# A change to a kernel

A Trainium2 kernel in Tile for eight cores. Each change is traced through the code before it is run; then its result is given, and at the end why.

## The inputs

From the reference program:

~~~python
kernel_name = 'mk_adaln_d1_jaxref_r4_0b277d'
~~~

The reference program's inputs, by name, type and shape, before any split over the cores:

~~~text
L0_attn_x: bfloat16 [2, 2048, 256]
L0_attn_W_q: bfloat16 [256, 256]
L0_attn_b_q: bfloat16 [256]
L0_attn_W_k: bfloat16 [256, 256]
L0_attn_b_k: bfloat16 [256]
L0_attn_W_v: bfloat16 [256, 256]
L0_attn_b_v: bfloat16 [256]
L0_attn_W_o: bfloat16 [256, 256]
L0_attn_b_o: bfloat16 [256]
L0_attn_W_s: bfloat16 [256, 256]
L0_ffn_router_w: bfloat16 [256, 8]
L0_ffn_router_b: bfloat16 [8]
L0_ffn_w1: bfloat16 [8, 256, 1024]
L0_ffn_b1: bfloat16 [8, 1024]
L0_ffn_w2: bfloat16 [8, 1024, 256]
L0_ffn_b2: bfloat16 [8, 256]
L0_c: bfloat16 [2, 256]
L0_wmod: bfloat16 [256, 1536]
~~~

## The kernel

This version passes the check below.

~~~python
import concourse.bass as bass
import concourse.tile as tile
from concourse import mybir
from concourse.masks import make_identity
from concourse.kernels.custom_comms.mesh import tile_mesh_alltoall_device, tile_mesh_allgather_device
BF = mybir.dt.bfloat16
HF = mybir.dt.float16
F32 = mybir.dt.float32
I32 = mybir.dt.int32
U32 = mybir.dt.uint32
A = mybir.AluOpType
ACT = mybir.ActivationFunctionType
X = mybir.AxisListType.X
GRP = [list(range(8))]
CENTER = 4.0
OFF = 2.0
NS = 1024
WARM = 14
FORCE = 0.5
def input_shard_spec():
    hd = ("core_b", "hbm")
    return {
        "L0_attn_W_s": (None, hd),
        "L0_attn_W_k": (None, hd),
        "L0_attn_W_v": (None, hd),
        "L0_attn_b_k": (hd,),
    }
def kernel(tc, ins, outs):
    nc = tc.nc
    out = outs[0]
    ins = {k: v[tuple(slice(None) for _ in v.shape)] for k, v in ins.items()}
    x = ins["L0_attn_x"]
    pid = nc.partition_id()
    bat = pid // 4
    st = tc.sbuf_pool(name="static", bufs=1)
    with st as st, nc.allow_non_contiguous_dma("small strided loads"), nc.allow_low_precision("bf16 compute"):
        body(tc, nc, ins, out, x, pid, bat, st)
def body(tc, nc, ins, out, x, pid, bat, st):
    V, S, G, T, SP = nc.vector, nc.scalar, nc.gpsimd, nc.tensor, nc.sync
    def tl(shape, dt, name):
        return st.tile(shape, dt, name=name)
    xx = tl([128, 4, 8, 256], HF, "xx")
    x_sb = xx[:, 0:2, :, :].rearrange("p a b d -> p (a b d)").bitcast(BF).rearrange("p (j i d) -> p j i d", j=4, i=4)
    xb = x[bass.ds(bat, 1), :, :].rearrange("o (p jj i) d -> (o p) jj i d", p=128, jj=4)
    warm = tl([128, 512], HF, "warm")
    V.memset(warm[:], 0.0)
    for i in range(2):
        SP.dma_start(out=x_sb[:, :, i, :], in_=xb[:, :, i, :])
    cTb = tl([128, 2, 1], BF, "cTb")
    S.dma_start(out=cTb[:, :, 0], in_=ins["L0_c"][bass.ds(bat, 1), :].rearrange("b (kt k) -> k (b kt)", k=128))
    cT = tl([128, 2, 2], BF, "cT")
    wmod = tl([128, 2, 1536], BF, "wmod")
    wmr = ins["L0_wmod"].rearrange("(kt k) n -> k kt n", k=128)
    SP.dma_start(out=wmod[:, :, 0:512], in_=wmr[:, :, 0:512])
    wq = tl([128, 2, 256], BF, "wq")
    SP.dma_start(out=wq[:], in_=ins["L0_attn_W_q"].rearrange("(kt k) n -> k kt n", k=128))
    ws = tl([128, 2, 64], BF, "ws")
    S.dma_start(out=ws[:], in_=ins["L0_attn_W_s"].rearrange("(kt k) n -> k kt n", k=128))
    wk = tl([128, 2, 64], BF, "wk")
    G.dma_start(out=wk[:], in_=ins["L0_attn_W_k"].rearrange("(kt k) n -> k kt n", k=128))
    wv = tl([128, 2, 64], BF, "wv")
    SP.dma_start(out=wv[:], in_=ins["L0_attn_W_v"].rearrange("(kt k) n -> k kt n", k=128))
    bkr = tl([1, 64], BF, "bkr")
    SP.dma_start(out=bkr[:], in_=ins["L0_attn_b_k"].unsqueeze(0))
    bq = tl([128, 2], BF, "bq")
    SP.dma_start(out=bq[:], in_=ins["L0_attn_b_q"].rearrange("(kt k) -> k kt", k=128))
    SP.dma_start(out=x_sb[:, :, 2, :], in_=xb[:, :, 2, :])
    SP.dma_start(out=x_sb[:, :, 3, :], in_=xb[:, :, 3, :])
    SP.dma_start(out=cT[:].rearrange("k b t -> k (b t)"), in_=ins["L0_c"].rearrange("b (kt k) -> k (b kt)", k=128))
    ET = mybir.EngineType
    manual = tc.manual_schedule(engines={ET.PE, ET.Activation, ET.DVE, ET.Pool})
    manual.__enter__()
    identf = tl([128, 128], F32, "identf")
    make_identity(nc, identf[:])
    identb = tl([128, 128], BF, "identb")
    G.tensor_copy(out=identb[:], in_=identf[:])
    identh = tl([128, 128], HF, "identh")
    G.tensor_copy(out=identh[:], in_=identf[:])
    maskA = tl([128, 128], F32, "maskA")
    maskB = tl([128, 4], F32, "maskB")
    onesS = tl([128, 4], HF, "onesS")
    wsx = tl([128, 2, 4, 32], HF, "wsx")
    wkv = tl([128, 2, 192], HF, "wkv")
    brow = tl([1, 4, 32], HF, "brow")
    sh = tl([128, 4, 4, 32], HF, "sh")
    one1 = tl([1, 1], HF, "one1")
    Vx = tl([128, 16, 4, 32], HF, "Vx")
    ones_row = tl([1, 512], HF, "ones_row")
    onesf = tl([128, 128], F32, "onesf")
    mhalf = tl([128, 1], F32, "mhalf")
    V.memset(wsx[:], 0.0)
    V.memset(wkv[:, :, 0:128], 0.0)
    V.memset(mhalf[:], -0.5)
    V.memset(brow[:], 0.0)
    V.memset(one1[:], 1.0)
    V.memset(Vx[:], 1.0)
    V.memset(sh[:], 0.0)
    V.memset(onesf[:], 1.0)
    for t in (maskA, maskB, onesS):
        V.memset(t[:], 0.0)
    for h in range(4):
        r = slice(32 * h, 32 * h + 16)
        G.memset(maskA[r, 32 * h:32 * h + 16], 1.0 / NS)
        G.memset(maskB[r, h:h + 1], 1.0)
        G.memset(onesS[r, h:h + 1], 1.0)
    pi = tl([128, 1], I32, "pi")
    G.iota(pi[:], [[0, 1]], base=0, channel_multiplier=1)
    pm = tl([128, 1], I32, "pm")
    e16 = tl([128, 1], F32, "e16")
    epsb = tl([128, 1], F32, "epsb")
    V.memset(epsb[:], 1e-5)
    hT = tl([128, 2, 4, 512], HF, "hT")
    QT0 = tl([128, 4, 512], HF, "QT0")
    QT = tl([128, 4, 512], HF, "QT")
    KT = tl([128, 4, 512], HF, "KT")
    Kx = tl([128, 8, 128], HF, "Kx")
    Mb = tl([128, 128], HF, "Mb")
    kb8 = tl([128, 8], HF, "kb8")
    outn = tl([128, 4, 8, 64], HF, "outn")
    recv = tl([128, 4, 8, 64], HF, "recv")
    modr = tl([128, 1024], F32, "modr")
    x1 = tl([128, 4, 256], F32, "x1")
    def silu(dst, src, shape, nm):
        e = tl(shape, F32, nm + "_e")
        S.activation(out=e[:], in_=src, func=ACT.Exp, scale=-1.0)
        V.tensor_scalar(out=e[:], in0=e[:], scalar1=1.0, scalar2=None, op0=A.add)
        V.reciprocal(out=e[:], in_=e[:])
        V.tensor_tensor(out=dst, in0=src, in1=e[:], op=A.mult)
    ap = tc.alloc_tile_pool(name="ap", bufs=1, space=bass.MemoryType.PSUM)
    asb = tc.alloc_tile_pool(name="asb", bufs=2)
    def ps2(name):
        return ap.tile([128, 2, 512], F32, name=name, tag="s", bufs=3)
    mp = [ap, 1]
    def misc(shape, dt, name):
        return mp[0].tile(shape, dt, name=name, tag="misc", bufs=mp[1])
    def accb(shape, dt, name):
        return ap.tile(shape, dt, name=name, tag="acc", bufs=1)
    pw = misc([128, 512], F32, "pw")
    def keep_warm(n):
        for _ in range(n):
            T.matmul(pw[:], lhsT=warm[:, 0:128], rhs=warm[:], start=True, stop=True)
    scb = tl([128, 2, 1], HF, "scb")
    sc2 = tl([128, 2, 2], HF, "sc2")
    sacol = tl([128, 4], F32, "sacol")
    mv = tl([128, 4, 4, 2], F32, "mv")
    rstd = tl([128, 4, 4], F32, "rstd")
    xn = xx[:, 2:4, :, :].rearrange("p a (c b) d -> p (a c) b d", c=2)
    nmr = tl([128, 4, 4], F32, "nmr")
    def bn(i):
        st6 = asb.tile([128, 4, 6], F32, name="st6")
        for jj in range(4):
            V.bn_stats(out=st6[:, jj, :], in_=x_sb[:, jj, i, :])
        for jj in range(4):
            V.bn_aggr(out=mv[:, i, jj, :], in_=st6[:, jj, :])
    def nrsqrt(y, v, shape, nm, iters):
        t = asb.tile(shape, F32, name=nm + "t", tag=nm + "t")
        V.tensor_scalar(out=t[:].bitcast(I32), in0=v.bitcast(I32), scalar1=1, scalar2=None, op0=A.logical_shift_right)
        V.tensor_scalar(out=y.bitcast(I32), in0=t[:].bitcast(I32), scalar1=-1.0, scalar2=1597463007.0, op0=A.mult, op1=A.add)
        for _ in range(iters):
            V.scalar_tensor_tensor(out=t[:], in0=v, scalar=0.5, in1=y, op0=A.mult, op1=A.mult)
            V.tensor_tensor(out=t[:], in0=t[:], in1=y, op=A.mult)
            V.scalar_tensor_tensor(out=y, in0=t[:], scalar=-1.5, in1=y, op0=A.add, op1=A.mult)
    def rst(i):
        if i == 0:
            S.activation(out=rstd[:, i:i + 2, :], in_=mv[:, i:i + 2, :, 1], func=ACT.Sqrt, bias=epsb[:])
            V.reciprocal(out=rstd[:, i:i + 2, :], in_=rstd[:, i:i + 2, :])
        else:
            ve = asb.tile([128, 2, 4], F32, name="ve4")
            V.tensor_scalar(out=ve[:], in0=mv[:, i:i + 2, :, 1], scalar1=1e-5, scalar2=None, op0=A.add)
            nrsqrt(rstd[:, i:i + 2, :], ve[:], [128, 2, 4], "ln1", 2)
        V.scalar_tensor_tensor(out=nmr[:, i:i + 2, :], in0=mv[:, i:i + 2, :, 0], scalar=-1.0, in1=rstd[:, i:i + 2, :], op0=A.mult, op1=A.mult)
    def xnorm(i, split):
        for jj in range(4):
            if split and jj % 2 and 2 * i + jj < 5:
                S.activation(out=xn[:, i, jj, :], in_=x_sb[:, jj, i, :], func=ACT.Identity, scale=rstd[:, i, jj:jj + 1], bias=nmr[:, i, jj:jj + 1])
            else:
                (V if split or i == 2 and jj % 2 else G).tensor_scalar(out=xn[:, i, jj, :], in0=x_sb[:, jj, i, :], scalar1=mv[:, i, jj, 0:1], scalar2=rstd[:, i, jj:jj + 1], op0=A.subtract, op1=A.mult)
    def htrans(i):
        pt = ps2("pt")
        ptb = pt[:].rearrange("p a b -> p (a b)").bitcast(HF).rearrange("p (a b) -> p a b", a=2)[:, :, 0:512]
        for kt in range(2):
            for jj in range(4):
                T.transpose(ptb[:, kt, jj * 128:(jj + 1) * 128], xn[:, i, jj, kt * 128:(kt + 1) * 128], identh[:])
        return ptb
    def hevac(i, ptb):
        if i == 0:
            V.tensor_scalar(out=hT[:, 0, i, :], in0=ptb[:, 0, :], scalar1=sacol[:, 2:3], scalar2=sacol[:, 0:1], op0=A.mult, op1=A.add)
        else:
            S.activation(out=hT[:, 0, i, :], in_=ptb[:, 0, :], func=ACT.Identity, scale=sacol[:, 2:3], bias=sacol[:, 0:1])
        V.tensor_scalar(out=hT[:, 1, i, :], in0=ptb[:, 1, :], scalar1=sacol[:, 3:4], scalar2=sacol[:, 1:2], op0=A.mult, op1=A.add)
    def qproj(i, pq, eng):
        for kt in range(2):
            T.matmul(pq, lhsT=wqx[:, kt, :], rhs=hT[:, kt, i, :], start=kt == 0, stop=kt == 1)
        qo = QT0[:, i, :].rearrange("p (s j q) -> p j s q", s=8, j=4)
        pqv = pq.rearrange("p (j s q) -> p j s q", s=8, j=4)
        if eng is S:
            S.activation(out=qo, in_=pqv, func=ACT.Identity, bias=bqc[:])
        else:
            V.tensor_scalar(out=qo, in0=pqv, scalar1=bqc[:], scalar2=None, op0=A.add)
    def kproj(i, pk):
        for kt in range(2):
            T.matmul(pk, lhsT=wkv[:, kt, 0:128], rhs=hT[:, kt, i, :], start=kt == 0, stop=kt == 1)
        S.activation(out=KT[:, i, :], in_=pk, func=ACT.Identity, bias=bkc[:])
    def vmm(i):
        pv = ps2("pv")
        pvv = pv[:].rearrange("p a (b c) -> p (a b) c", b=2)
        for jj in range(4):
            for kt in range(2):
                T.matmul(pvv[:, jj, 0:192], lhsT=hT[:, kt, i, jj * 128:(jj + 1) * 128], rhs=wkv[:, kt, :], start=kt == 0, stop=kt == 1)
        return pvv
    def kxevac(i, pvv):
        V.tensor_copy(out=Kx[:, 4 * i:4 * i + 4, :], in_=pvv[:, :, 0:128])
    def vxevac(i, pvv):
        S.copy(out=Vx[:, 4 * i:4 * i + 4, :, 0:16], in_=pvv[:, :, 128:192].rearrange("p t (h d) -> p t h d", h=4))
    def qshift(i, getp):
        pz = getp([128, 512], F32, "pz")
        T.matmul(pz[:], lhsT=Mb[:], rhs=QT0[:, i, :], start=True, stop=True)
        P = asb.tile([128, 512], HF, name="P")
        V.scalar_tensor_tensor(out=P[:], in0=pz[:], scalar=1.0 / 64, in1=QT0[:, i, :], op0=A.mult, op1=A.mult)
        yield
        pe2 = getp([128, 4, 16], F32, "pe2")
        for qt in range(4):
            T.matmul(pe2[:, qt, 0:4], lhsT=P[:, qt * 128:(qt + 1) * 128], rhs=onesS[:], start=True, stop=True)
            T.matmul(pe2[:, qt, 4:12], lhsT=QT0[:, i, qt * 128:(qt + 1) * 128], rhs=kb8[:], start=True, stop=True)
        m16 = asb.tile([128, 4, 8], F32, name="m16")
        V.tensor_copy(out=m16[:], in_=pe2[:, :, 4:12])
        va = asb.tile([128, 4, 4], F32, name="va")
        V.tensor_tensor(out=va[:], in0=m16[:, :, 0:4], in1=m16[:, :, 0:4], op=A.mult)
        V.scalar_tensor_tensor(out=va[:], in0=pe2[:, :, 0:4], scalar=64.0, in1=va[:], op0=A.mult, op1=A.subtract)
        V.tensor_scalar(out=va[:], in0=va[:], scalar1=1e-12, scalar2=1e30, op0=A.max, op1=A.min)
        y = asb.tile([128, 4, 4], F32, name="y_")
        if i == 0:
            S.activation(out=y[:], in_=va[:], func=ACT.Sqrt)
        else:
            nrsqrt(y[:], va[:], [128, 4, 4], "sd", 1)
        V.scalar_tensor_tensor(out=m16[:, :, 0:4], in0=m16[:, :, 0:4], scalar=-OFF, in1=m16[:, :, 4:8], op0=A.add, op1=A.add)
        if i == 0:
            V.scalar_tensor_tensor(out=sh[:, :, :, 16], in0=y[:], scalar=-CENTER, in1=m16[:, :, 0:4], op0=A.mult, op1=A.subtract)
        else:
            V.scalar_tensor_tensor(out=y[:], in0=y[:], scalar=CENTER, in1=va[:], op0=A.mult, op1=A.mult)
            V.tensor_tensor(out=sh[:, :, :, 16], in0=y[:], in1=m16[:, :, 0:4], op=A.subtract)
        yield
        yield
        psh = getp([128, 512], F32, "psh")
        for qt in range(4):
            T.matmul(psh[:, qt * 128:(qt + 1) * 128], lhsT=sh[:, qt, :, :].rearrange("p h c -> p (h c)"), rhs=identh[:], start=True, stop=True)
        V.tensor_tensor(out=QT[:, i, :], in0=psh[:], in1=QT0[:, i, :], op=A.add)
    wqT = tl([128, 2, 256], HF, "wqT")
    wqx = tl([128, 2, 128], HF, "wqx")
    bqc = tl([128, 1], F32, "bqc")
    bkc = tl([128, 1], F32, "bkc")
    wsf = [wsx[:, ct, :, :].rearrange("p h d -> p (h d)") for ct in range(2)]
    if True:
        keep_warm(WARM)
        bn(0)
        silu(scb[:], cTb[:], [128, 2, 1], "sb1")
        S.activation(out=nmr[0:1, 3, 0:1], in_=epsb[0:1, :], func=ACT.Sqrt)
        bn(1)
        V.tensor_copy(out=wsx[:, :, :, 0:16], in_=ws[:].rearrange("p k (h d) -> p k h d", h=4))
        ptr = ps2("ptr")
        ptrb = ptr[:].rearrange("p a b -> p (a b)").bitcast(BF)[:, 0:512].rearrange("p (a b) -> p a b", a=2)
        for kt in range(2):
            for mt in range(2):
                T.transpose(ptrb[:, mt, kt * 128:(kt + 1) * 128], wq[:, kt, mt * 128:(mt + 1) * 128], identb[:])
        S.copy(out=wqT[:], in_=ptrb)
        psm = accb([128, 4], F32, "psm")
        for m in range(4):
            for kt in range(2):
                T.matmul(psm[:, m:m + 1], lhsT=wmod[:, kt, m * 128:(m + 1) * 128], rhs=scb[:, kt, :], start=kt == 0, stop=kt == 1)
        rst(0)
        keep_warm(13)
        xnorm(0, True)
        xnorm(1, True)
        ptb0 = htrans(0)
        V.tensor_copy(out=wkv[:, :, 0:128].rearrange("p k (h d) -> p k h d", h=4)[:, :, :, 0:16],
                      in_=wk[:].rearrange("p k (h d) -> p k h d", h=4))
        V.tensor_copy(out=wkv[:, :, 128:192], in_=wv[:])
        V.tensor_copy(out=brow[:, :, 0:16], in_=bkr[:].rearrange("p (h d) -> p h d", h=4))
        V.tensor_scalar(out=pm[:], in0=pi[:], scalar1=31, scalar2=None, op0=A.bitwise_and)
        V.tensor_scalar(out=e16[:], in0=pm[:], scalar1=16.0, scalar2=None, op0=A.is_equal)
        V.tensor_copy(out=sacol[:, 0:2], in_=psm[:, 0:2])
        V.tensor_scalar(out=sacol[:, 2:4], in0=psm[:, 2:4], scalar1=1.0, scalar2=None, op0=A.add)
        hevac(0, ptb0)
        ptb1 = htrans(1)
        hevac(1, ptb1)
        pv0 = vmm(0)
        kxevac(0, pv0)
        pv1 = vmm(1)
        S.copy(out=Kx[:, 4:8, :], in_=pv1[:, :, 0:128])
        psw = accb([128, 2, 256], F32, "psw")
        for rt in range(2):
            for ct in range(2):
                T.matmul(psw[:, 0, rt * 128:(rt + 1) * 128], lhsT=wqT[:, ct, rt * 128:(rt + 1) * 128], rhs=wsf[ct], start=ct == 0, stop=ct == 1)
        for ct in range(2):
            T.matmul(psw[:, 1, 0:1], lhsT=wsf[ct], rhs=bq[:, ct:ct + 1], start=ct == 0, stop=ct == 1)
        T.matmul(psw[:, 1, 1:2], lhsT=brow[:].rearrange("p h d -> p (h d)"), rhs=one1[:], start=True, stop=True)
        S.mul(out=wqx[:], in_=psw[:, 0, :].rearrange("p (a b) -> p a b", a=2), mul=0.25)
        S.mul(out=bqc[:], in_=psw[:, 1, 0:1], mul=0.25)
        V.tensor_tensor(out=bkc[:], in0=psw[:, 1, 1:2], in1=e16[:], op=A.add)
        V.tensor_scalar(out=kb8[:, 4:8], in0=maskB[:], scalar1=psw[:, 1, 1:2], scalar2=None, op0=A.mult)
        p0 = ps2("p0")
        qproj(0, p0[:, 0, :], S)
        vxevac(0, pv0)
        vxevac(1, pv1)
        nt = NS // 128
        pm2 = accb([128, 512], F32, "pm2")
        for t in range(nt):
            T.matmul(pm2[:, 0:128], lhsT=Kx[:, t, :], rhs=Kx[:, t, :], start=t == 0, stop=t == nt - 1)
        for t in range(nt):
            T.matmul(pm2[:, 128:129], lhsT=Kx[:, t, :], rhs=Vx[:, t, 0, 16:17], start=t == 0, stop=t == nt - 1)
        V.tensor_tensor(out=Mb[:], in0=pm2[:, 0:128], in1=maskA[:], op=A.mult)
        V.tensor_scalar(out=kb8[:, 0:4], in0=maskB[:], scalar1=pm2[:, 128:129], scalar2=1.0 / NS, op0=A.mult, op1=A.mult)
        kproj(0, p0[:, 1, :])
        p1 = ps2("p1")
        g0 = qshift(0, lambda sh_, dt, nm: accb(sh_, dt, nm))
        next(g0)
        kproj(1, p1[:, 0, :])
        for _ in g0:
            pass
        silu(sc2[:], cT[:], [128, 2, 2], "sb2")
        bn(2)
        bn(3)
        rst(2)
        xnorm(2, False)
        xnorm(3, False)
    manual.__exit__(None, None, None)
    def kvfill(i):
        pt = misc([128, 2, 512], HF, "ptf")
        for jj in range(4):
            for kt in range(2):
                T.transpose(pt[:, kt, jj * 128:(jj + 1) * 128], xn[:, i, jj, kt * 128:(kt + 1) * 128], identh[:])
        for kt in range(2):
            V.tensor_scalar(out=hT[:, kt, i, :], in0=pt[:, kt, :], scalar1=sacol[:, 2 + kt:3 + kt], scalar2=sacol[:, kt:kt + 1], op0=A.mult, op1=A.add)
        yield
        pk = misc([128, 512], F32, "pkf")
        for kt in range(2):
            T.matmul(pk[:], lhsT=wkv[:, kt, 0:128], rhs=hT[:, kt, i, :], start=kt == 0, stop=kt == 1)
        V.tensor_scalar(out=KT[:, i, :], in0=pk[:], scalar1=bkc[:], scalar2=None, op0=A.add)
        yield
        pv = misc([128, 4, 64], F32, "pvf")
        for jj in range(4):
            for kt in range(2):
                T.matmul(pv[:, jj, :], lhsT=hT[:, kt, i, jj * 128:(jj + 1) * 128], rhs=wkv[:, kt, 128:192], start=kt == 0, stop=kt == 1)
        V.tensor_copy(out=Vx[:, 4 * i:4 * i + 4, :, 0:16], in_=pv[:].rearrange("p t (h d) -> p t h d", h=4))
        yield
    SP.dma_start(out=wmod[:, :, 512:1536], in_=wmr[:, :, 512:1536])
    xresb = tl([128, 4, 256], BF, "xresb")
    for b in range(2):
        xo = x[b, :, :].rearrange("(s pp jj i) d -> s jj pp i d", s=8, pp=16, jj=4)
        for jj in range(4):
            SP.dma_start(out=xresb[64 * b + 16 * jj:64 * b + 16 * jj + 16, :, :],
                         in_=xo[bass.ds(pid, 1), jj, :, :, :].rearrange("o pp i d -> (o pp) i d"))
    wo = tl([128, 4, 256], BF, "wo")
    G.memset(wo[:], 0.0)
    for h in range(4):
        SP.dma_start(out=wo[32 * h:32 * h + 16, :, :], in_=ins["L0_attn_W_o"].rearrange("(g h d) n -> h d g n", g=4, h=4)[h, :, :, :])
    won = tl([128, 2, 256], BF, "won")
    SP.dma_start(out=won[:], in_=ins["L0_attn_W_o"].rearrange("(kt k) n -> k kt n", k=128))
    bvc = tl([128, 2], BF, "bvc")
    SP.dma_start(out=bvc[:], in_=ins["L0_attn_b_v"].rearrange("(kt k) -> k kt", k=128))
    bor = tl([1, 256], BF, "bor")
    SP.dma_start(out=bor[:], in_=ins["L0_attn_b_o"].unsqueeze(0))
    rw = tl([128, 2, 8], BF, "rw")
    SP.dma_start(out=rw[:], in_=ins["L0_ffn_router_w"].rearrange("(kt k) e -> k kt e", k=128))
    rwf = tl([128, 2, 8], F32, "rwf")
    rb = tl([1, 8], BF, "rb")
    SP.dma_start(out=rb[:], in_=ins["L0_ffn_router_b"].unsqueeze(0))
    rbf = tl([1, 8], F32, "rbf")
    G.tensor_copy(out=rwf[:], in_=rw[:])
    G.tensor_copy(out=rbf[:], in_=rb[:])
    b1r = tl([64, 128], BF, "b1r")
    SP.dma_start(out=b1r[:], in_=ins["L0_ffn_b1"].rearrange("e (m k) -> (e m) k", k=128))
    b2 = tl([128, 8, 256], BF, "b2")
    SP.dma_start(out=b2[:], in_=ins["L0_ffn_b2"].unsqueeze(0).to_broadcast([128, 8, 256]))
    w1 = tl([128, 8, 2, 1024], BF, "w1")
    w2 = tl([128, 8, 8, 256], BF, "w2")
    for e in range(8):
        SP.dma_start(out=w1[:, e, :, :], in_=ins["L0_ffn_w1"][e, :, :].rearrange("(kt k) f -> k kt f", k=128))
        SP.dma_start(out=w2[:, e, :, :], in_=ins["L0_ffn_w2"][e, :, :].rearrange("(kt k) f -> k kt f", k=128))
    b1 = tl([128, 64], F32, "b1")
    sco = tl([128, 4, 8], F32, "sco")
    sTx = tl([128, 4, 128], F32, "sTx")
    sc = tl([128, 4, 128], F32, "sc")
    h2 = tl([128, 4, 256], HF, "h2")
    mc = tl([128, 4, 8], HF, "mc")
    off = tl([128, 4, 8], F32, "off")
    posm = tl([128, 4, 8], HF, "posm")
    oh = hT[:].rearrange("p k i (c t) -> p (k i c) t", c=4).rearrange("p (i e) t -> p i e t", i=4)
    ohT = xx[:, 0:2, :, :].rearrange("p a b d -> p (a b d)").rearrange("p (e i t) -> p e i t", e=8, i=4)
    xg = xx[:, 2, :, :].rearrange("p b d -> p (b d)").rearrange("p (k e t) -> p k e t", k=2, e=8)
    y = xx[:, 3, :, :]
    thrc8 = tl([128, 8], F32, "thrc8")
    def modstage():
        yield
        scx = tl([128, 2, 2, 64], HF, "scx")
        for b in range(2):
            for kt in range(2):
                V.tensor_copy(out=scx[:, kt, b, :], in_=sc2[:, b, kt:kt + 1].to_broadcast([128, 64]))
        for n in range(1, 3):
            pmd = misc([128, 512], F32, "pmd")
            for kt in range(2):
                T.matmul(pmd[:], lhsT=scx[:, kt, :, :].rearrange("p b t -> p (b t)"), rhs=wmod[:, kt, n * 512:(n + 1) * 512], start=kt == 0, stop=kt == 1)
            V.tensor_copy(out=modr[:, (n - 1) * 512:n * 512], in_=pmd[:])
            yield
        sg = tl([128, 256], F32, "sg")
        for idx in (0, 3):
            g = modr[:, idx * 256:(idx + 1) * 256]
            V.tensor_scalar(out=sg[:], in0=g, scalar1=0.0, scalar2=2.0, op0=A.is_ge, op1=A.mult)
            V.scalar_tensor_tensor(out=g, in0=g, scalar=-1.0, in1=g, op0=A.mult, op1=A.max)
            V.tensor_scalar(out=g, in0=g, scalar1=0.25, scalar2=None, op0=A.max)
            V.scalar_tensor_tensor(out=g, in0=sg[:], scalar=-1.0, in1=g, op0=A.add, op1=A.mult)
        V.tensor_scalar(out=modr[:, 512:768], in0=modr[:, 512:768], scalar1=1.0, scalar2=None, op0=A.add)
        pb = misc([128, 256], F32, "pb")
        for kt in range(2):
            T.matmul(pb[0:1, :], lhsT=bvc[:, kt:kt + 1], rhs=won[:, kt, :], start=kt == 0, stop=kt == 1)
        bo2 = tl([1, 256], BF, "bo2")
        V.tensor_tensor(out=bo2[:], in0=pb[0:1, :], in1=bor[:], op=A.add)
        SP.dma_start(out=wo[16:17, 0, :], in_=bo2[:])
        yield
    def routergen():
        pcol = misc([128, 2, 2, 2], F32, "pcol")
        for w, c0 in ((0, 768), (1, 1024)):
            for k2 in range(2):
                for kt in range(2):
                    T.matmul(pcol[:, w, k2, :], lhsT=wmod[:, kt, c0 + k2 * 128:c0 + k2 * 128 + 128], rhs=sc2[:, :, kt], start=kt == 0, stop=kt == 1)
        sbc = tl([128, 2, 2], F32, "sbc")
        V.tensor_copy(out=sbc[:], in_=pcol[:, 0, :, :])
        cbc = tl([128, 2, 2], F32, "cbc")
        V.tensor_scalar(out=cbc[:], in0=pcol[:, 1, :, :], scalar1=1.0, scalar2=None, op0=A.add)
        for kt in range(2):
            for b in range(2):
                V.tensor_scalar(out=rwc[:, kt, b, :], in0=rwf[:, kt, :], scalar1=cbc[:, kt, b:b + 1], scalar2=None, op0=A.mult)
        yield
        yield
        pk2 = misc([128, 2, 8], F32, "pk2")
        for b in range(2):
            r = slice(64 * b, 64 * b + 64)
            for kt in range(2):
                T.matmul(pk2[r, 0, :], lhsT=onesf[:, 0:64], rhs=rwc[:, kt, b, :], start=kt == 0, stop=kt == 1)
            for kt in range(2):
                T.matmul(pk2[r, 1, :], lhsT=sbc[:, kt, b:b + 1].to_broadcast([128, 64]), rhs=rwf[:, kt, :], start=kt == 0, stop=False)
            T.matmul(pk2[r, 1, :], lhsT=onesf[0:1, 0:64], rhs=rbf[:], start=False, stop=True)
        V.tensor_copy(out=cs[:], in_=pk2[:, 0, :])
        V.tensor_copy(out=kk[:], in_=pk2[:, 1, :])
        yield
    rwc = tl([128, 2, 2, 8], F32, "rwc")
    cs = tl([128, 8], F32, "cs")
    kk = tl([128, 8], F32, "kk")
    def b1gen():
        pb1 = misc([128, 64], BF, "pb1")
        T.transpose(pb1[:], b1r[:], identb[0:64, 0:64])
        V.tensor_copy(out=b1[:], in_=pb1[:])
        yield
    ga, sbm, cbm, gb = modr[:, 0:256], modr[:, 256:512], modr[:, 512:768], modr[:, 768:1024]
    def own(i, last=False):
        pa = misc([128, 256], F32, "pa")
        for b in range(2):
            for hg in range(4):
                T.matmul(pa[64 * b:64 * b + 64, :], lhsT=recv[:, i, 4 * b + hg, :], rhs=wo[:, hg, :], start=hg == 0, stop=hg == 3)
        t1 = asb.tile([128, 256], F32, name="t1")
        V.tensor_tensor(out=t1[:], in0=pa[:], in1=ga, op=A.mult)
        V.tensor_tensor(out=x1[:, i, :], in0=t1[:], in1=xresb[:, i, :], op=A.add)
        st6 = asb.tile([128, 6], F32, name="st6b")
        V.bn_stats(out=st6[:], in_=x1[:, i, :])
        if not last:
            yield
        pht = misc([128, 2, 128], F32, "pht")
        for kt in range(2):
            T.transpose(pht[:, kt, :], x1[:, i, kt * 128:(kt + 1) * 128], identf[:])
        hnT = asb.tile([128, 2, 128], F32, name="hnT")
        if last:
            S.copy(out=hnT[:], in_=pht[:])
        else:
            V.tensor_copy(out=hnT[:], in_=pht[:])
        mv2 = asb.tile([128, 2], F32, name="mv2")
        V.bn_aggr(out=mv2[:], in_=st6[:])
        nmu = asb.tile([128, 1], F32, name="nmu")
        V.tensor_scalar(out=nmu[:], in0=mv2[:, 0:1], scalar1=-1.0, scalar2=None, op0=A.mult)
        rs2 = asb.tile([128, 1], F32, name="rs2")
        G.tensor_scalar(out=rs2[:], in0=mv2[:, 1:2], scalar1=1e-5, scalar2=None, op0=A.add)
        G.tensor_tensor(out=rs2[:], in0=rs2[:], in1=mhalf[:], op=A.pow)
        hn = asb.tile([128, 256], F32, name="hn")
        V.tensor_scalar(out=hn[:], in0=x1[:, i, :], scalar1=nmu[:], scalar2=rs2[:], op0=A.add, op1=A.mult)
        G.tensor_tensor(out=hn[:], in0=hn[:], in1=cbm, op=A.mult)
        G.tensor_tensor(out=h2[:, i, :], in0=hn[:], in1=sbm, op=A.add)
        if not last:
            yield
        pl = misc([128, 8], F32, "pl")
        for b in range(2):
            for kt in range(2):
                T.matmul(pl[64 * b:64 * b + 64, :], lhsT=hnT[:, kt, 64 * b:64 * b + 64], rhs=rwc[:, kt, b, :], start=kt == 0, stop=kt == 1)
        lg = asb.tile([128, 8], F32, name="lg")
        V.scalar_tensor_tensor(out=lg[:], in0=cs[:], scalar=nmu[:], in1=pl[:], op0=A.mult, op1=A.add)
        V.scalar_tensor_tensor(out=lg[:], in0=lg[:], scalar=rs2[:], in1=kk[:], op0=A.mult, op1=A.add)
        mx = asb.tile([128, 1], F32, name="mx")
        V.tensor_reduce(out=mx[:], in_=lg[:], axis=X, op=A.max, negate=True)
        if not last:
            yield
            yield
        ex = asb.tile([128, 8], F32, name="ex")
        se = asb.tile([128, 1], F32, name="se")
        S.activation(out=ex[:], in_=lg[:], func=ACT.Exp, bias=mx[:], accum_out=se[:])
        V.reciprocal(out=se[:], in_=se[:])
        exr = asb.tile([128, 8, 16], F32, name="exr")
        V.tensor_scalar(out=exr[:], in0=ex[:].unsqueeze(2).to_broadcast([128, 8, 16]), scalar1=se[:], scalar2=None, op0=A.mult)
        V.tensor_copy(out=sco[:, i, :], in_=exr[:, :, 0])
        if not last:
            yield
            yield
        pst = misc([128, 128], F32, "pst")
        T.transpose(pst[:], exr[:].rearrange("p e g -> p (e g)"), identf[:])
        V.tensor_copy(out=sTx[:, i, :], in_=pst[:])
        tile_mesh_alltoall_device(tc, sc[:, i, :], sTx[:, i, :], "R (S g) f -> S (R g) f", {"g": 16}, replica_groups=GRP)
        yield
    okc = tl([128, 10], F32, "okc")
    def vrange():
        vv = Vx[:, :, :, 0:16].rearrange("p t h d -> p (t h) d")
        vm = asb.tile([128, 2], F32, name="vm")
        V.tensor_reduce(out=vm[:, 0:1], in_=vv, axis=mybir.AxisListType.XY, op=A.max)
        V.tensor_reduce(out=vm[:, 1:2], in_=vv, axis=mybir.AxisListType.XY, op=A.min)
        V.tensor_scalar(out=okc[:, 8:9], in0=vm[:, 0:1], scalar1=3000.0, scalar2=16.0, op0=A.is_le, op1=A.mult)
        V.tensor_scalar(out=okc[:, 9:10], in0=vm[:, 1:2], scalar1=-3000.0, scalar2=16.0, op0=A.is_ge, op1=A.mult)
        yield
    ls = tl([128, 2], F32, "ls")
    thr82 = tl([128, 8, 2], F32, "thr82")
    pg = tl([128, 1], I32, "pg")
    V.tensor_scalar(out=pg[:], in0=pi[:], scalar1=15, scalar2=None, op0=A.bitwise_and)
    gcol = tl([128, 1], F32, "gcol")
    V.tensor_scalar(out=gcol[:], in0=pg[:], scalar1=1.0, scalar2=None, op0=A.add)
    iof = tl([128, 128], F32, "iof")
    G.iota(iof[:], [[1, 128]], base=0, channel_multiplier=0, allow_small_or_imprecise_dtypes=True)
    ioh = tl([128, 128], HF, "ioh")
    G.tensor_copy(out=ioh[:], in_=iof[:])
    maskG = tl([128, 16], HF, "maskG")
    V.tensor_scalar(out=maskG[:], in0=iof[:, 1:17], scalar1=gcol[:], scalar2=None, op0=A.is_equal)
    tri = tl([128, 128], HF, "tri")
    G.memset(tri[:], 1.0)
    G.affine_select(out=tri[:], in_=tri[:], pattern=[[1, 128]], base=0, channel_multiplier=-1, compare_op=A.is_gt, fill=0.0)
    onesh = tl([128, 128], HF, "onesh")
    G.memset(onesh[:], 1.0)
    def search(lo, nt, rounds, nm="s"):
        V.memset(lo, 0.0)
        thr = tl([128, 1], F32, nm + "thr")
        V.tensor_scalar(out=thr[:], in0=gcol[:], scalar1=1.0 / 16, scalar2=None, op0=A.mult)
        step = 1.0
        for rnd in range(rounds):
            step /= 16.0
            cmp_ = asb.tile([128, 512], BF, name="cmp_", bufs=1)
            cnt = asb.tile([128, 1], HF, name="cnt")
            V.tensor_scalar(out=cmp_[:, 0:nt * 128], in0=sc[:, 0:nt, :].rearrange("p i t -> p (i t)"), scalar1=thr[:], scalar2=None, op0=A.is_ge, op1=A.add, accum_out=cnt[:])
            yield
            pc = misc([128, 16], F32, "pc")
            T.matmul(pc[:], lhsT=cnt[:].to_broadcast([128, 128]), rhs=maskG[:], start=True, stop=True)
            tb = asb.tile([128, 1], F32, name="tb")
            V.scalar_tensor_tensor(out=tb[:], in0=gcol[:], scalar=step / 16.0, in1=lo, op0=A.mult, op1=A.add)
            ge = asb.tile([128, 16], F32, name="ge")
            n = asb.tile([128, 1], F32, name="n")
            V.tensor_scalar(out=ge[:], in0=pc[:], scalar1=512.0, scalar2=None, op0=A.is_ge, op1=A.add, accum_out=n[:])
            V.scalar_tensor_tensor(out=thr[:], in0=n[:], scalar=step, in1=tb[:], op0=A.mult, op1=A.add)
            V.scalar_tensor_tensor(out=lo, in0=n[:], scalar=step, in1=lo, op0=A.mult, op1=A.add)
    steps = [(i, kt) for i in range(4) for kt in range(16)]
    pes = {}
    accs = {}
    def qk(s):
        i, kt = steps[s]
        pl_ = []
        for hp in range(2):
            ps = ps2("ps")
            for hh in range(2):
                r = slice(64 * hp + 32 * hh, 64 * hp + 32 * hh + 32)
                T.matmul(ps[:, hh, :], lhsT=KT[r, kt // 4, (kt % 4) * 128:(kt % 4) * 128 + 128], rhs=QT[r, i, :], start=True, stop=True)
            pl_.append(ps)
        out_ = []
        for hp in range(2):
            pe = asb.tile([128, 2, 512], BF, name="pe", tag="pe", bufs=8)
            S.activation(out=pe[:], in_=pl_[hp][:], func=ACT.Exp)
            out_.append(pe)
        pes[s] = out_
    def normalize(i, acc):
        at = asb.tile([128, 16, 32], F32, name="at", bufs=1)
        V.transpose(out=at[:].rearrange("p k c -> p (k c)"), in_=acc[:])
        jk = asb.tile([128, 16], F32, name="jk")
        V.tensor_scalar(out=jk[:], in0=at[:, :, 16], scalar1=1e-31, scalar2=None, op0=A.is_ge, op1=A.add, accum_out=okc[:, 2 * i:2 * i + 1])
        V.tensor_scalar(out=jk[:], in0=at[:, :, 16], scalar1=1e35, scalar2=None, op0=A.is_le, op1=A.add, accum_out=okc[:, 2 * i + 1:2 * i + 2])
        rl = asb.tile([128, 16], F32, name="rl")
        V.reciprocal(out=rl[:], in_=at[:, :, 16])
        an = asb.tile([128, 16, 32], HF, name="an", bufs=1)
        V.tensor_tensor(out=an[:], in0=at[:], in1=rl[:].unsqueeze(2).to_broadcast([128, 16, 32]), op=A.mult)
        V.transpose(out=outn[:, i, :, :].rearrange("p s q -> p (s q)"), in_=an[:].rearrange("p k c -> p (k c)"))
    def av(s):
        i, kt = steps[s]
        if kt == 0:
            accs[i] = accb([128, 512], F32, "acc")
        pe = pes.pop(s)
        for h in range(4):
            T.matmul(accs[i][32 * h:32 * h + 32, :], lhsT=Vx[:, kt, h, :], rhs=pe[h // 2][:, h % 2, :], start=kt == 0, stop=kt == 15)
        if kt == 15:
            normalize(i, accs[i])
            tile_mesh_alltoall_device(tc, recv[:, i, :, :], outn[:, i, :, :], replica_groups=GRP)
    def qnext(i):
        pq = misc([128, 512], F32, "pqn")
        qproj(i, pq[:], V)
        yield
        yield from qshift(i, misc)
        yield
    from itertools import chain
    loc = tl([128, 1], F32, "loc")
    def candsearch():
        yield from search(loc[:], 3, 3, "c")
        tile_mesh_allgather_device(tc, thrc8[:].unsqueeze(2), loc[:], "R p f -> S p R f", replica_groups=GRP)
        yield
    fill = {0: chain(modstage(), kvfill(2), kvfill(3), qnext(1), b1gen(), routergen(), qnext(2), vrange()),
            23: own(0), 31: qnext(3), 38: own(1), 52: own(2), 60: candsearch()}
    order = {mybir.EngineType.PE, mybir.EngineType.Activation}
    with tc.manual_schedule(engines=order):
        qk(0)
        active = []
        for s in range(64):
            if s + 1 < 64:
                qk(s + 1)
            if s in fill:
                active.append(fill[s])
            if s == 63:
                for g in active:
                    for _ in g:
                        pass
            av(s)
            if active:
                if next(active[0], "end") == "end":
                    active.pop(0)
    def onehot(i, eng):
        pp = misc([128, 8], F32, "pp")
        T.matmul(pp[:], lhsT=tri[:], rhs=mc[:, i, :], start=True, stop=i == 0)
        for j in range(i):
            T.matmul(pp[:], lhsT=onesh[:], rhs=mc[:, j, :], start=False, stop=j == i - 1)
        if eng is G:
            posf = asb.tile([128, 8], F32, name="posf")
            V.tensor_tensor(out=posf[:], in0=pp[:], in1=off[:, i, :], op=A.add)
        else:
            V.tensor_tensor(out=posm[:, i, :], in0=pp[:], in1=off[:, i, :], op=A.add)
        if eng is G:
            for e in range(8):
                G.tensor_scalar(out=oh[:, i, e, :], in0=ioh[:], scalar1=posf[:, e:e + 1], scalar2=None, op0=A.is_equal)
            return
        eng.tensor_tensor(out=oh[:, i, :, :], in0=ioh[:].unsqueeze(1).to_broadcast([128, 8, 128]),
                          in1=posm[:, i, :].unsqueeze(2).to_broadcast([128, 8, 128]), op=A.is_equal)
    def cands(a, b):
        V.tensor_tensor(out=mc[:, a:b, :], in0=sco[:, a:b, :], in1=thrc8[:].unsqueeze(1).to_broadcast([128, b - a, 8]), op=A.is_ge)
        V.tensor_scalar(out=off[:, a:b, :], in0=mc[:, a:b, :], scalar1=-1000.0, scalar2=1000.0, op0=A.mult, op1=A.add)
    ap.release()
    tp = tc.alloc_tile_pool(name="tp", bufs=1, space=bass.MemoryType.PSUM)
    mp[:] = [tp, 2]
    def bank(shape, dt, name):
        return tp.tile(shape, dt, name=name, tag="bank", bufs=5)
    cands(0, 3)
    pgs = [[bank([128, 512], F32, "pgs") for _ in range(2)] for _ in range(2)]
    def gather(i):
        for g in range(2):
            for kt in range(2):
                T.matmul(pgs[g][kt][:], lhsT=h2[:, i, kt * 128:(kt + 1) * 128], rhs=oh[:, i, 4 * g:4 * g + 4, :].rearrange("p e t -> p (e t)"), start=i == 0, stop=i == 3)
    with tc.manual_schedule(engines={mybir.EngineType.PE}):
        for i in range(3):
            onehot(i, G if i == 2 else V)
        gather(0)
        gather(1)
        for _ in own(3, True):
            pass
        gather(2)
        cands(3, 4)
        onehot(3, V)
        gather(3)
        for g in range(2):
            S.copy(out=xg[:, 0, 4 * g:4 * g + 4, :], in_=pgs[g][0][:].rearrange("p (e t) -> p e t", e=4))
            V.tensor_copy(out=xg[:, 1, 4 * g:4 * g + 4, :], in_=pgs[g][1][:].rearrange("p (e t) -> p e t", e=4))
        pn = misc([128, 8], F32, "pn")
        for i in range(4):
            T.matmul(pn[:], lhsT=onesh[:], rhs=mc[:, i, :], start=i == 0, stop=i == 3)
        ovj = asb.tile([128, 10], F32, name="ovj")
        ov = asb.tile([128, 2], F32, name="ov")
        V.tensor_scalar(out=ovj[:, 0:8], in0=pn[:], scalar1=128.0, scalar2=None, op0=A.is_gt, op1=A.add, accum_out=ov[:, 0:1])
        V.tensor_scalar(out=ovj[:], in0=okc[:], scalar1=15.5, scalar2=None, op0=A.is_le, op1=A.add, accum_out=ov[:, 1:2])
        pal = misc([128, 2], F32, "pal")
        T.matmul(pal[:], lhsT=onesf[:], rhs=ov[:], start=True, stop=True)
        V.tensor_reduce(out=ls[:, 1:2], in_=pal[:], axis=X, op=A.add)
        lo = ls[:, 0:1]
        srch = search(lo, 4, 6)
        h1s = {}
        def hid(e):
            h1s[e] = [st.tile([128, 4, 128], HF, name="h1%d" % k, tag="h1%d" % k, bufs=3) for k in range(2)]
            phs = [bank([128, 4, 128], F32, "phs") for _ in range(2)]
            for m in range(8):
                for kt in range(2):
                    T.matmul(phs[m // 4][:, m % 4, :], lhsT=w1[:, e, kt, m * 128:(m + 1) * 128], rhs=xg[:, kt, e, :], start=kt == 0, stop=kt == 1)
            for m in (0, 4, 1, 5, 2, 6, 3, 7):
                bm = b1[:, e * 8 + m:e * 8 + m + 1]
                if m >= 4:
                    V.tensor_scalar(out=h1s[e][1][:, m - 4, :], in0=phs[m // 4][:, m % 4, :], scalar1=bm, scalar2=0.0, op0=A.add, op1=A.max)
                else:
                    S.activation(out=h1s[e][0][:, m, :], in_=phs[m // 4][:, m % 4, :], func=ACT.Relu, bias=bm)
        def slots(e):
            ptt = misc([128, 4, 128], HF, "ptt")
            for i in range(4):
                T.transpose(ptt[:, i, :], oh[:, i, e, :], identh[:])
            S.copy(out=ohT[:, e, :, :], in_=ptt[:])
        def outp(e):
            py = tp.tile([128, 256], F32, name="py", tag="py", bufs=1)
            for m in range(8):
                T.matmul(py[:], lhsT=h1s[e][m // 4][:, m % 4, :], rhs=w2[:, e, m, :], start=m == 0, stop=m == 7)
            V.tensor_tensor(out=y[:, e, :], in0=py[:], in1=b2[:, e, :], op=A.add)
        fin = tl([128, 4, 256], BF, "fin")
        ysc = tl([128, 8, 256], HF, "ysc")
        gt = tl([128, 4, 8], HF, "gt")
        gsb = tl([128, 8], F32, "gsb")
        def scale(e):
            V.tensor_scalar(out=ysc[:, e, :], in0=y[:, e, :], scalar1=gsb[:, e:e + 1], scalar2=None, op0=A.mult)
        next(srch)
        hid(0)
        for e in range(8):
            if next(srch, "end") == "end" and e == 6:
                tile_mesh_allgather_device(tc, thr82[:], ls[:], "R p f -> S p R f", replica_groups=GRP)
            slots(e)
            if e < 7:
                hid(e + 1)
            outp(e)
        V.tensor_tensor(out=gt[:], in0=sco[:], in1=thr82[:, :, 0].unsqueeze(1).to_broadcast([128, 4, 8]), op=A.is_ge)
        V.tensor_tensor(out=gt[:], in0=gt[:], in1=sco[:], op=A.mult)
        alf = asb.tile([128, 1], F32, name="alf")
        V.tensor_reduce(out=alf[:], in_=thr82[:, :, 1], axis=X, op=A.max)
        ali = tl([128, 1], I32, "ali")
        V.tensor_scalar(out=ali[:], in0=alf[:], scalar1=FORCE, scalar2=None, op0=A.is_gt)
        Gs = misc([128, 8], F32, "Gs")
        for e in range(8):
            for i in range(4):
                T.matmul(Gs[:, e:e + 1], lhsT=oh[:, i, e, :], rhs=gt[:, i, e:e + 1], start=i == 0, stop=i == 3)
        V.tensor_copy(out=gsb[:], in_=Gs[:])
        for e in range(8):
            scale(e)
        for i in range(4):
            pf = bank([128, 256], F32, "pf")[:]
            for e in range(8):
                T.matmul(pf, lhsT=ohT[:, e, i, :], rhs=ysc[:, e, :], start=e == 0, stop=e == 7)
            t2 = asb.tile([128, 256], F32, name="t2")
            V.tensor_tensor(out=t2[:], in0=pf, in1=gb, op=A.mult)
            V.tensor_tensor(out=fin[:, i, :], in0=t2[:], in1=x1[:, i, :], op=A.add)
    def slow():
        mx4 = asb.tile([128, 2], F32, name="mx4")
        mq = tp.tile([128, 512], F32, name="mq", tag="py", bufs=1)
        for i in range(4):
            for h in range(4):
                r = slice(32 * h, 32 * h + 32)
                for qt in range(4):
                    for kb in range(4):
                        pm_ = bank([128, 512], F32, "pm_")
                        T.matmul(pm_[:], lhsT=QT0[r, i, qt * 128:(qt + 1) * 128], rhs=KT[r, kb, :], start=True, stop=True)
                        V.tensor_reduce(out=mx4[:, min(kb, 1):min(kb, 1) + 1], in_=pm_[:], axis=X, op=A.max)
                        if kb:
                            V.tensor_tensor(out=mx4[:, 0:1], in0=mx4[:, 0:1], in1=mx4[:, 1:2], op=A.max)
                    V.tensor_scalar(out=sh[:, qt, h, 16:17], in0=mx4[:, 0:1], scalar1=-1.0, scalar2=None, op0=A.mult)
            psh = misc([128, 512], F32, "psh")
            for qt in range(4):
                T.matmul(psh[:, qt * 128:(qt + 1) * 128], lhsT=sh[:, qt, :, :].rearrange("p h c -> p (h c)"), rhs=identh[:], start=True, stop=True)
            V.tensor_tensor(out=QT[:, i, :], in0=psh[:], in1=QT0[:, i, :], op=A.add)
            for kt in range(16):
                pe = [asb.tile([128, 2, 512], BF, name="pe", tag="pe", bufs=8) for _ in range(2)]
                for h in range(4):
                    r = slice(32 * h, 32 * h + 32)
                    ps = bank([128, 512], F32, "ps")
                    T.matmul(ps[:], lhsT=KT[r, kt // 4, (kt % 4) * 128:(kt % 4) * 128 + 128], rhs=QT[r, i, :], start=True, stop=True)
                    S.activation(out=pe[h // 2][:, h % 2, :], in_=ps[:], func=ACT.Exp)
                for h in range(4):
                    T.matmul(mq[32 * h:32 * h + 32, :], lhsT=Vx[:, kt, h, :], rhs=pe[h // 2][:, h % 2, :], start=kt == 0, stop=kt == 15)
            normalize(i, mq)
            tile_mesh_alltoall_device(tc, recv[:, i, :, :], outn[:, i, :, :], replica_groups=GRP)
            for _ in own(i, True):
                pass
        for _ in search(ls[:, 0:1], 4, 6, "q"):
            pass
        tile_mesh_allgather_device(tc, thr82[:], ls[:], "R p f -> S p R f", replica_groups=GRP)
        V.tensor_tensor(out=gt[:], in0=sco[:], in1=thr82[:, :, 0].unsqueeze(1).to_broadcast([128, 4, 8]), op=A.is_ge)
        gtf = asb.tile([128, 4, 8], F32, name="gtf")
        V.tensor_tensor(out=gtf[:], in0=gt[:], in1=sco[:], op=A.mult)
        h2T = xx[:, 1, 4, :].rearrange("p (k t) -> p k t", k=2)
        acc_ = xx[:, 1, 0:2, :].rearrange("p a d -> p (a d)").bitcast(F32)
        t3 = xx[:, 1, 2:4, :].rearrange("p a d -> p (a d)").bitcast(F32)
        hb = xx[:, 0, 0:4, :].rearrange("p a (b t) -> p (a b) t", b=2)
        for i in range(4):
            pht = misc([128, 2, 128], HF, "pht2")
            for kt in range(2):
                T.transpose(pht[:, kt, :], h2[:, i, kt * 128:(kt + 1) * 128], identh[:])
            V.tensor_copy(out=h2T, in_=pht[:])
            V.memset(acc_, 0.0)
            for e in range(8):
                for m in range(8):
                    ph = bank([128, 128], F32, "ph")
                    for kt in range(2):
                        T.matmul(ph[:], lhsT=w1[:, e, kt, m * 128:(m + 1) * 128], rhs=h2T[:, kt, :], start=kt == 0, stop=kt == 1)
                    S.activation(out=hb[:, m, :], in_=ph[:], func=ACT.Relu, bias=b1[:, e * 8 + m:e * 8 + m + 1])
                py = tp.tile([128, 256], F32, name="py", tag="py", bufs=1)
                for m in range(8):
                    T.matmul(py[:], lhsT=hb[:, m, :], rhs=w2[:, e, m, :], start=m == 0, stop=m == 7)
                V.tensor_tensor(out=t3, in0=py[:], in1=b2[:, e, :], op=A.add)
                V.scalar_tensor_tensor(out=acc_, in0=t3, scalar=gtf[:, i, e:e + 1], in1=acc_, op0=A.mult, op1=A.add)
            V.tensor_tensor(out=acc_, in0=acc_, in1=gb, op=A.mult)
            V.tensor_tensor(out=fin[:, i, :], in0=acc_, in1=x1[:, i, :], op=A.add)
    def deliver():
        allo = xx[:].rearrange("p a b d -> p (a b d)").bitcast(BF).rearrange("p (e k f) -> p e k f", e=4, k=2).rearrange("p e k (i d) -> p (e k) i d", i=4)
        tile_mesh_allgather_device(tc, allo, fin[:], "R p i d -> S p R i d", replica_groups=GRP)
        for b in range(2):
            ov = out[b, :, :].rearrange("(s pp jj i) d -> jj pp s (i d)", s=8, pp=16, jj=4)
            for jj in range(4):
                r = slice(64 * b + 16 * jj, 64 * b + 16 * jj + 16)
                eng = SP if jj % 2 else S
                eng.dma_start(out=ov[jj, :, :, :], in_=allo[r, :, :, :].rearrange("p s i d -> p s (i d)"))
    deliver()
    alarm = nc.values_load(ali[0:1, 0:1], min_val=0, max_val=1)
    with tc.If(alarm != 0):
        slow()
        deliver()
    asb.release()
    tp.release()
~~~

## The check

Each version is built for the chip and then run in the instruction-level simulator with its race detector on. The run must end, and the outputs must be finite and agree with the reference within bounds. A version can fail by a data race, a semaphore race, a deadlock, NaN or inf, wrong values, a read of memory that it has not written, or a refusal by the build. The simulator fills memory that was never written with NaN and refuses most reads of bytes that still belong to an earlier tile. Tile gives a tile its slot at its first write; tiles of one tag take their slots in the order in which the code first writes them, while other ready work may be reordered; a deadlock over slots is found when the kernel is built.

## Change 1, to the kernel above

~~~diff
--- before.py
+++ after.py
@@ -2,6 +2,7 @@
 import concourse.tile as tile
 from concourse import mybir
 from concourse.masks import make_identity
+from concourse.libnrt import PhysicalAddress, get_dma_mask_from_physical, logical_to_physical_core_id
 from concourse.kernels.custom_comms.mesh import tile_mesh_alltoall_device, tile_mesh_allgather_device
 BF = mybir.dt.bfloat16
 HF = mybir.dt.float16
@@ -17,6 +18,8 @@
 NS = 1024
 WARM = 14
 FORCE = 0.5
+NP = 2
+n4 = 4 // NP
 def input_shard_spec():
     hd = ("core_b", "hbm")
     return {
@@ -85,7 +88,6 @@
     sh = tl([128, 4, 4, 32], HF, "sh")
     one1 = tl([1, 1], HF, "one1")
     Vx = tl([128, 16, 4, 32], HF, "Vx")
-    ones_row = tl([1, 512], HF, "ones_row")
     onesf = tl([128, 128], F32, "onesf")
     mhalf = tl([128, 1], F32, "mhalf")
     V.memset(wsx[:], 0.0)
@@ -686,7 +688,8 @@
         srch = search(lo, 4, 6)
         h1s = {}
         def hid(e):
-            h1s[e] = [st.tile([128, 4, 128], HF, name="h1%d" % k, tag="h1%d" % k, bufs=3) for k in range(2)]
+            hs = (Kx[:].rearrange("p t c -> p (t c)"), outn[:, 0:2, :, :].rearrange("p i s c -> p (i s c)"), outn[:, 2:4, :, :].rearrange("p i s c -> p (i s c)"))[e % 3]
+            h1s[e] = [hs[:, k * 512:(k + 1) * 512].rearrange("p (m t) -> p m t", m=4) for k in range(2)]
             phs = [bank([128, 4, 128], F32, "phs") for _ in range(2)]
             for m in range(8):
                 for kt in range(2):
@@ -707,8 +710,9 @@
             for m in range(8):
                 T.matmul(py[:], lhsT=h1s[e][m // 4][:, m % 4, :], rhs=w2[:, e, m, :], start=m == 0, stop=m == 7)
             V.tensor_tensor(out=y[:, e, :], in0=py[:], in1=b2[:, e, :], op=A.add)
-        fin = tl([128, 4, 256], BF, "fin")
-        ysc = tl([128, 8, 256], HF, "ysc")
+        fin = wmod[:, 1, 512:1536].rearrange("p (i d) -> p i d", i=4)
+        allo = tl([128, NP, 8, n4 * 256], BF, "allo")
+        ysc = wmod[:].rearrange("p a b -> p (a b)")[:, 0:2048].bitcast(HF).rearrange("p (e d) -> p e d", e=8)
         gt = tl([128, 4, 8], HF, "gt")
         gsb = tl([128, 8], F32, "gsb")
         def scale(e):
@@ -739,7 +743,7 @@
             pf = bank([128, 256], F32, "pf")[:]
             for e in range(8):
                 T.matmul(pf, lhsT=ohT[:, e, i, :], rhs=ysc[:, e, :], start=e == 0, stop=e == 7)
-            t2 = asb.tile([128, 256], F32, name="t2")
+            t2 = asb.tile([128, 256], F32, name="t1")
             V.tensor_tensor(out=t2[:], in0=pf, in1=gb, op=A.mult)
             V.tensor_tensor(out=fin[:, i, :], in0=t2[:], in1=x1[:, i, :], op=A.add)
     def slow():
@@ -802,19 +806,37 @@
                 V.scalar_tensor_tensor(out=acc_, in0=t3, scalar=gtf[:, i, e:e + 1], in1=acc_, op0=A.mult, op1=A.add)
             V.tensor_tensor(out=acc_, in0=acc_, in1=gb, op=A.mult)
             V.tensor_tensor(out=fin[:, i, :], in0=acc_, in1=x1[:, i, :], op=A.add)
-    def deliver():
-        allo = xx[:].rearrange("p a b d -> p (a b d)").bitcast(BF).rearrange("p (e k f) -> p e k f", e=4, k=2).rearrange("p e k (i d) -> p (e k) i d", i=4)
-        tile_mesh_allgather_device(tc, allo, fin[:], "R p i d -> S p R i d", replica_groups=GRP)
+    def write(k):
         for b in range(2):
-            ov = out[b, :, :].rearrange("(s pp jj i) d -> jj pp s (i d)", s=8, pp=16, jj=4)
+            ov = out[b, :, :].rearrange("(s pp jj k i) d -> k jj pp s (i d)", s=8, pp=16, jj=4, k=NP)
             for jj in range(4):
                 r = slice(64 * b + 16 * jj, 64 * b + 16 * jj + 16)
-                eng = SP if jj % 2 else S
-                eng.dma_start(out=ov[jj, :, :, :], in_=allo[r, :, :, :].rearrange("p s i d -> p s (i d)"))
+                (SP if jj % 2 else S).dma_start(out=ov[k, jj, :, :, :], in_=allo[r, k, :, :])
+    def deliver():
+        with tc.collective(replica_groups=GRP, shared_outs=[allo[:]], sems=NP) as cc:
+            for arm in tc.SwitchCoreId([mybir.EngineType.Pool]):
+                rank = arm.logical % 8
+                pa = PhysicalAddress.from_phys(logical_to_physical_core_id(arm.logical % 128 - rank, arm.node_id_4, trn_type="TRN2"), node_id=arm.node_id_4)
+                mask = get_dma_mask_from_physical(arm.pa.phys, pa.phys)
+                for k in range(NP):
+                    cc.remote_dma(allo[:, k, rank, :], fin[:, k * n4:(k + 1) * n4, :].rearrange("p i d -> p (i d)"), remote_sem=cc.sems[k],
+                                  pid=pa.pnc, routing_id=pa.rid, dma_engine_mask=mask)
+                print(arm, rank, pa, bin(mask)) if arm.logical<9 else None
+                if rank == 0:
+                    for k in range(NP):
+                        cc.wait_inc(cc.sems[k], 8 * bin(mask).count("1"), acquire=[allo[:, k, :, :]])
+        for k in range(NP):
+            write(k)
     deliver()
     alarm = nc.values_load(ali[0:1, 0:1], min_val=0, max_val=1)
     with tc.If(alarm != 0):
         slow()
-        deliver()
+        with tc.collective(replica_groups=GRP, shared_outs=[allo[:]], sems=NP) as cc:
+            for k in range(NP):
+                inc = cc.remote_dma_broadcast_einops(allo[:, k, :, :], fin[:, k * n4:(k + 1) * n4, :].rearrange("p i d -> p (i d)"), remote_sem=cc.sems[k], repeat="R p f -> S p R f")
+            for k in range(NP):
+                cc.wait_inc(cc.sems[k], inc, acquire=[allo[:, k, :, :]])
+        for k in range(NP):
+            write(k)
     asb.release()
     tp.release()
~~~

### Trace

1. The hunks in order.
- The imports add `PhysicalAddress`, `get_dma_mask_from_physical` and `logical_to_physical_core_id`. Constants `NP = 2` and `n4 = 2` are added.
- `ones_row` is removed.
- `hid` takes its h1 buffers from `Kx`, `outn[:, 0:2]` and `outn[:, 2:4]` by `e % 3`, in place of tags h10 and h11.
- `fin` and `ysc` become views of `wmod`. `allo` becomes a new static tile `[128, 2, 8, 512]` BF instead of a view of `xx`.
- `t2` uses the name `t1` in `asb`.
- `write(k)` stores half k of `allo`. `deliver` becomes a hand-built collective with two semaphores, `SwitchCoreId` on Pool, `remote_dma` and `wait_inc`.
- The slow branch gets its own collective, a broadcast.

2. `ones_row`: is it used anywhere? Its only appearance is its `tl(...)` line, which is the line removed. The matmuls needing a row of ones use `onesf[0:1, 0:64]`. Closed.

3. h1 shapes. `Kx` is [128, 8, 128], so 1024 HF elements. k=0 takes 0:512 and k=1 takes 512:1024, each viewed as 4 × 128. `outn[:, 0:2]` is 2·8·64 = 1024, also HF. The shapes and dtype match the old tiles.

4. Is anything in `Kx` still wanted? The readers of `Kx` are the `pm2` matmuls of the first section, long before `hid(0)`. For `outn`, the last readers are the alltoalls after `normalize(i)`. `own(3, True)` consumes `recv[:, 3]`, and `gather(3)` follows it before `xg` exists, so locally the exchange is well advanced. The send of `outn[:, 2:4]` must still have finished reading before `hid(2)` writes. These are named tile accesses, which Tile orders as WAR. The helper's internals are not printed.

5. Rotation with three buffers. `hid(0)` uses Kx, `hid(1)` outn low and `hid(2)` outn high. `hid(3)` uses Kx again and is issued at e=2, after `outp(0)` has read Kx at e=0. `hid(6)` returns to Kx at e=5, after `outp(3)`. `hid(7)` uses outn low after `outp(4)`. The distance equals that of `bufs=3`, so no live value is overwritten in program order. In the slow branch `normalize` rewrites `outn[:, i]` whole before its own exchange, with no h1 reader left.

6. `wmod` views: do `fin` and `ysc` overlap? The flat row is 2 × 1536 = 3072. `ysc` covers 0:2048 and `fin` covers 1536+512 = 2048 to 3072. They are disjoint. `ysc` needs 8·256 = 2048 and `fin` 4·256 = 1024, so both fit exactly. BF to HF is a same-width bitcast.

7. `wmod` readers: `psm`, `pmd` and `pcol` all lie in the attention stage, in `fill[0]`, which is drained by s=63 at the latest. `scale(e)` and `fin` are written afterwards, and the slow branch reads no `wmod`. Closed by tile dependencies on one tile.

8. `t2` with name `t1`: shape [128, 256] F32 in `asb`, the same as in `own`. Two slots are used in order, and each tile is consumed by the next instruction. No slot cycle appears.

9. Space. Added: `allo` 2·8·512·2 = 16384 bytes. Freed: h1 6·1024 = 6144, fin 2048, ysc 4096, the old t2 tag 2048, and up to 1024 for `ones_row`. Growth is about 1 to 2 KiB. The total cannot be formed because the exchange helpers' buffers are not printed, so no refusal is claimed.

10. `write(k)` indices. The row index factors as s, pp, jj, k, i with 8·16·4·2·2 = 2048. The source `allo[r, k, :, :]` is [16, 8, 512] and the destination is [16, 8, (2·256)]. The partition r enters through dim 0 only. k=0 carries fin rows 0:2 and k=1 rows 2:4, matching `fin[:, k * n4:(k + 1) * n4, :]`. The addressing is right where `allo` holds data.

11. Who receives? Take arm.logical = 0: rank = 0 and the argument of `logical_to_physical_core_id` is 0 − 0 = 0. Arm 3: rank = 3, argument 3 − 3 = 0. Arm 7: rank = 7, argument 7 − 7 = 0. So `pa` names the group's core 0 on every arm, and `pid=pa.pnc, routing_id=pa.rid` sends there. Each core issues two `remote_dma`, k = 0 and 1, into `allo[:, k, rank, :]` of core 0. No loop over destinations exists. After all eight, core 0 holds ranks 0 to 7 in both halves.

12. What fills `allo` on core 3? The possible writers are `remote_dma` with a destination of core 3, which step 11 excludes, and the broadcast inside `tc.If(alarm != 0)`, which comes later and only on alarm. There is no memset and no local copy. The tile is new. The former `allo` was a view of `xx`, filled by `tile_mesh_allgather_device` on every core. On ranks 1 to 7 the new tile has no writer at all before the stores.

13. Do those ranks skip the stores? `if rank == 0:` encloses only `wait_inc`. The lines `for k in range(NP): write(k)` stand outside both `SwitchCoreId` and the rank test, so all eight cores run them. On core 3, write(0), b=0, jj=0 reads `allo[0:16, 0, :, :]`, which is 16·8·512 elements never written. Sixteen DMAs per core do the same. `shared_outs=[allo[:]]` declares that a peer may write the tile but puts no bytes there.

14. Could only core 0 matter? If the check compares core 0's output alone, the values there could be right. But the check also names a read of unwritten memory, and seven cores make that read on every schedule. The printed lines do not say whose output is compared.

15. The count on core 0: it waits for `8 * bin(mask).count("1")` using the mask from its own address to itself. Senders use masks from their own address to core 0. If the popcounts differ, the threshold is wrong: too high hangs, too low passes early. The code of `get_dma_mask_from_physical` is not printed, so this stays open. The Trainium skill's DMA page says the semaphore counts engines that finish independently and that only the full count means the data landed, so the sum must match exactly.

16. Slow branch: the broadcast to all with `inc` and an unconditional wait is consistent. It would fill every core, but runs only when `ali` is set, which the passing path does not show for these inputs.

17. Weighing. The reuse of `Kx`, `outn` and `wmod` holds. The delivery sends only to rank 0 while every rank stores `allo`, so ranks 1 to 7 read never-written SBUF on any schedule. That ranks above the possible mask mismatch. The NaN fill would also reach seven outputs, but the read comes first. The forecast is a read of unwritten memory. The remaining chance of a pass is that only core 0's output counts and a copy of unwritten bytes is tolerated.

Verdict before the run: it reads memory that it has not written, or goes out of bounds (chance of passing: 14 in 100).

### Result

The version read memory that it had not written, or went out of bounds.

~~~text
concourse.bass_interp.WorkerFailure: Worker process crashed during simulation: 3 (exit code 1), 4 (exit code 1), 5 (exit code 1), 6 (exit code 1), 7 (exit code 1)
Worker 3 raised RuntimeError: Attempt to read data for sbuf tensor allo_2082 (id: 336) accessed memory that's uninitialized
(The other workers' errors are in this exception's `raised`, and on stderr.)
~~~

## Trying a fix

Steps 11 to 13 found it. The message names `allo_2082` on worker 3 and lists workers 3 to 7, the cores that `pa` never addresses. Each core's tile needs all eight ranks before `write(k)`; the slow branch's split broadcast supplies them while keeping both halves.

~~~diff
--- before.py
+++ after.py
@@ -815,15 +815,8 @@
     def deliver():
         with tc.collective(replica_groups=GRP, shared_outs=[allo[:]], sems=NP) as cc:
-            for arm in tc.SwitchCoreId([mybir.EngineType.Pool]):
-                rank = arm.logical % 8
-                pa = PhysicalAddress.from_phys(logical_to_physical_core_id(arm.logical % 128 - rank, arm.node_id_4, trn_type="TRN2"), node_id=arm.node_id_4)
-                mask = get_dma_mask_from_physical(arm.pa.phys, pa.phys)
-                for k in range(NP):
-                    cc.remote_dma(allo[:, k, rank, :], fin[:, k * n4:(k + 1) * n4, :].rearrange("p i d -> p (i d)"), remote_sem=cc.sems[k],
-                                  pid=pa.pnc, routing_id=pa.rid, dma_engine_mask=mask)
-                print(arm, rank, pa, bin(mask)) if arm.logical<9 else None
-                if rank == 0:
-                    for k in range(NP):
-                        cc.wait_inc(cc.sems[k], 8 * bin(mask).count("1"), acquire=[allo[:, k, :, :]])
+            for k in range(NP):
+                inc = cc.remote_dma_broadcast_einops(allo[:, k, :, :], fin[:, k * n4:(k + 1) * n4, :].rearrange("p i d -> p (i d)"), remote_sem=cc.sems[k], repeat="R p f -> S p R f")
+            for k in range(NP):
+                cc.wait_inc(cc.sems[k], inc, acquire=[allo[:, k, :, :]])
         for k in range(NP):
             write(k)
~~~

Every sender now fills its rank's slice of both halves on all eight cores, and each store waits for the count that the broadcast returns, so no rank reads unwritten bytes and the hand-made mask count is gone. The same call was already built in the slow branch. The remaining risks are a race or wrong values in the reused `outn` and `wmod` bytes, which the crash could have hidden; a pass is more likely than not. Chance of passing: 80 in 100.

The patched version passed the check.

The pass confirms that a broadcast filling `allo` on every core ends the unwritten read and gives right values; the patched version was not run on a chip. It cures the fault but gives up the sends to rank 0 alone. Storing on rank 0 only is another place to mend, untested. Workers 3 to 7 are not all of "the cores that `pa` never addresses": cores 1 and 7 belong there too.

## Why change 1 failed

The check's rule decides the case: a DMA store that reads never-written SBUF fails. A wait supplies no bytes: here `wait_inc` itself holds no engine and makes later users of the buffers in `acquire` wait. Before the change, `tile_mesh_allgather_device` filled `allo` on every core ahead of the stores.

On a chip (not run) the failing version would likely store leftover SBUF bytes on ranks 1 to 7, while rank 0 does receive all eight slices.

The trace in hindsight. The forecast was right. Steps 11 to 13 decided it.

Step 7 is false in "`psm`, `pmd` and `pcol` all lie in the attention stage, in `fill[0]`": the `psm` matmuls stand in the opening manual section, before `fill`. Its "the slow branch reads no `wmod`" holds only for the weights, since `fin` is now a view of `wmod` and the slow branch's broadcast reads `fin`. Its conclusion stands.

Step 14's doubt, whose output is compared, stays open: the patched version delivers to all eight cores, so its pass does not settle it. Step 15 rested on the unprinted mask function. The patched version drops `8 * bin(mask).count("1")` for the `inc` that the broadcast returns, so whether the old count was wrong is not tested. Step 4 left the helper's internals open. The pass bears out the reuse of `Kx`, `outn` and `wmod` as run, in the patched version as a whole.

To carry over. When an all-core exchange is replaced by sends to one rank, check that every core which still reads the receive buffer has a writer for it, since a wait or a `shared_outs` declaration puts no bytes there.
